# A change to a kernel

A Trainium2 kernel in raw Bass. Each change is traced through the code before it is run; then its result is given, and at the end why.

## The inputs

From the reference program:

~~~python
kernel_name = 'mk_xattn_seq_d2_seqx_r4_93c8c7'
~~~

The reference program's inputs, by name, type and shape:

~~~text
x: float32 [4, 512, 320]
ctx_768: float32 [4, 1601, 192]
L0_xattn_n1_g: float32 [320]
L0_xattn_n1_b: float32 [320]
L0_xattn_q1: float32 [320, 320]
L0_xattn_k1: float32 [320, 320]
L0_xattn_v1: float32 [320, 320]
L0_xattn_o1_w: float32 [320, 320]
L0_xattn_o1_b: float32 [320]
L0_xattn_n2_g: float32 [320]
L0_xattn_n2_b: float32 [320]
L0_xattn_q2: float32 [320, 320]
L0_xattn_k2: float32 [192, 320]
L0_xattn_v2: float32 [192, 320]
L0_xattn_o2_w: float32 [320, 320]
L0_xattn_o2_b: float32 [320]
L0_xattn_n3_g: float32 [320]
L0_xattn_n3_b: float32 [320]
L0_xattn_ff_w1: float32 [320, 2560]
L0_xattn_ff_b1: float32 [2560]
L0_xattn_ff_w2: float32 [1280, 320]
L0_xattn_ff_b2: float32 [320]
L1_xattn_n1_g: float32 [320]
L1_xattn_n1_b: float32 [320]
L1_xattn_q1: float32 [320, 320]
L1_xattn_k1: float32 [320, 320]
L1_xattn_v1: float32 [320, 320]
L1_xattn_o1_w: float32 [320, 320]
L1_xattn_o1_b: float32 [320]
L1_xattn_n2_g: float32 [320]
L1_xattn_n2_b: float32 [320]
L1_xattn_q2: float32 [320, 320]
L1_xattn_k2: float32 [192, 320]
L1_xattn_v2: float32 [192, 320]
L1_xattn_o2_w: float32 [320, 320]
L1_xattn_o2_b: float32 [320]
L1_xattn_n3_g: float32 [320]
L1_xattn_n3_b: float32 [320]
L1_xattn_ff_w1: float32 [320, 2560]
L1_xattn_ff_b1: float32 [2560]
L1_xattn_ff_w2: float32 [1280, 320]
L1_xattn_ff_b2: float32 [320]
~~~

## The kernel

This version passes the check below. Parts that the changes do not touch are left out, as marked.

~~~python
from contextlib import ExitStack
import concourse.bass as bass
from concourse import mybir
F32 = mybir.dt.float32
F32R = mybir.dt.float32r
ALU = mybir.AluOpType
ACT = mybir.ActivationFunctionType
AX_X = mybir.AxisListType.X
P = 128
B, T, D = 4, 512, 320
L = 2
J, C = 1601, 192
H, DH = 20, 16
F = 4 * D
EPS = 1e-5
HG = 4
G = H // HG
TT = T // P
KC = 3
DC = [(c * P, min(P, D - c * P)) for c in range(KC)]
CC = C // 2
JP = J + 1
JT = (J + P - 1) // P
JN = [(n, min(512, JP - n)) for n in range(0, JP, 512)]
FM = F // P
RING = 3
DRING = 4
QK_RING = 3
class Attn:
    def __init__(self, keys, key_rows, units, pieces, mt_at, stage, slot0, kt0, num0):
        self.keys = keys
        self.kt = len(key_rows)
        self.key_rows = key_rows
        self.units = units
        self.pieces = pieces
        self.turn_at, self.spread_at = ([p[2] for p in pieces].index(kind) for kind in ("turn", "spread"))
        self.mt_at = mt_at
        self.mt_last = mt_at == self.kt - 1
        self.stage = stage
        self.slots = 4 * self.kt + 2
        self.slot0, self.kt0, self.num0 = slot0, kt0, num0
    def turn_slot(self, g):
        if isinstance(g, int) and g == 0:
            return self.slot0
        return g * self.slots + (self.slot0 + 1 - self.slots + 4 * (self.mt_at + 1))
    def bank_at(self, g):
        return g * (2 * len(self.pieces)) + (POS[self.stage] + 2 * len(self.units))
HALF = 802
SELF_UNITS = [(h, (q, q + 1), 0, T) for h in range(HG) for q in range(0, TT, 2)]
CROSS_UNITS = [(h, (q,), n, min(HALF, JP - n)) for h in range(HG) for q in range(TT) for n in (0, HALF)]
SELF_PIECES = [(0, 1, "unit"), (0, 3, "unit"), (0, 4, "turn"), (1, 0, "unit"), (1, 1, "spread"), (1, 3, "unit"),
               (1, 4, "unit"), (2, 1, "unit"), (2, 3, "unit"), (3, 1, "unit")]
CROSS_PIECES = [(0, 3, "turn"), (1, 0, "spread"), (1, 3, "unit"), (1, 4, "unit")]
CROSS_PIECES += [(k, place, "unit") for k in range(2, 12) for place in (1, 3, 4)]
SELF = Attn(T, [P] * TT, SELF_UNITS, SELF_PIECES, 3, "max1", 0, 0, 0)
CROSS = Attn(JP, [min(P, J - k * P) for k in range(JT)], CROSS_UNITS, CROSS_PIECES, 11,
             "max2", G * SELF.slots, G * SELF.kt, G)
assert all(len(a.pieces) == len(a.units) + 2 for a in (SELF, CROSS))
SLOTS = G * (SELF.slots + CROSS.slots)
KTS = G * (SELF.kt + CROSS.kt)
GROUPS = 2 * G
KT_CREDIT = 2 + TT
assert SELF.slots % RING == 0 and CROSS.slots % RING == 0 and SELF.kt0 % 2 == 0 and CROSS.kt0 % 2 == 0
STAGES = [("t1", KC, 1, 0), ("q1", KC, 1, 0), ("k1", KC, 1, 0), ("v1", TT, 1, 3),
          ("max1", G * len(SELF_UNITS) + 2 * (G + 1), 2, 0), ("o1", TT, 1, 0), ("t2", KC, 1, 0), ("q2", KC, 1, 0),
          ("tc", 2 * len(JN), 1, 0), ("k2", KC * len(JN), 1, 0), ("v2", JT, 1, 1),
          ("max2", G * len(CROSS_UNITS) + 2 * (G + 1), 2, 0), ("o2", TT, 1, 0), ("t3", KC, 1, 1), ("ff1", FM, 2, 0),
          ("ff2", TT, 1, 0)]
POS, COUNT, WIDTH, SKIP = {}, {}, {}, {}
BANKS = 0
for _name, _n, _w, _skip in STAGES:
    POS[_name], COUNT[_name], WIDTH[_name], SKIP[_name] = BANKS, _n, _w, _skip
    BANKS += _n * _w + _skip
assert BANKS % DRING == 0 and all(POS[s] % DRING == 0 for s in ("max1", "max2", "ff1"))
def done(stage, i=None):
    return POS[stage] + (COUNT[stage] if i is None else i + 1) * WIDTH[stage]
def begin(stage, i):
    return POS[stage] + (i + 1) * WIDTH[stage]
def step(stage, i):
    return WIDTH[stage] + (SKIP[stage] if i == COUNT[stage] - 1 else 0)
KEY_JOBS = [(c, n, cols) for n, cols in JN for c in range(KC)]
ROW_JOBS = [(c, 0, T) for c in range(KC)]
QK0 = {"q1": 0, "k1": KC, "q2": 2 * KC, "k2": 3 * KC}
QK_TILES = 3 * KC + len(KEY_JOBS)
assert QK_TILES % QK_RING == 0
STACK = {"q": (0, 1, 0), "k": (0, 0, 1)}
K_ROWS = 3 * DH
Q_ROWS = 64
STAGE_DMAS = 4
STORE_DMAS = 3
SMALL = ["q1", "k1", "v1", "q2"]
def blocks_kernel(nc, x, ctx_in, w, out):
    es = ExitStack()
    with es:
        def sb(name, shape, dt=F32):
            return es.enter_context(nc.sbuf_tensor(name, shape, dt))
        def sem(name):
            return es.enter_context(nc.semaphore(name))
        wsq = {n: sb("w_" + n, [P, KC, D]) for n in SMALL}
        wo = {n: sb("w_" + n, [P, G, D]) for n in ("o1", "o2")}
        wctx = {n: sb("w_" + n, [CC, 2, D]) for n in ("k2", "v2")}
# ... lines 102 to 106 left out
        X = sb("X", [P, TT, D])
        XN = sb("XN", [P, TT, D])
        HN = sb("HN", [P, TT, D])
# ... lines 110 to 113 left out
        CT = sb("CT", [P, JT, C])
        cT_OA = sb("cT_OA", [P, 2 * JP])
        cT = cT_OA[0:CC, :].rearrange("p (c n) -> p c n", c=2)
        OA = cT_OA[:, 0:(G + 1) * T].rearrange("p (g n) -> p g n", g=G + 1)
        V_uT = sb("V_uT", [P, FM * T])
        V = V_uT[:, 0:JT * D].rearrange("p (k n) -> p k n", k=JT)
        uT = V_uT[:, :].rearrange("p (m n) -> p m n", m=FM)
        KS = sb("KS", [P, 2, 2, JP], F32R)
        QS = sb("QS", [P, 2, HG, T], F32R)
        VS = sb("VS", [P, 2, JT, HG, 32])
        ET = sb("ET", [P, 2, HG, T])
        QK = ET[:, :, :, :].rearrange("p a h n -> p (a h) n")
        OU = sb("OU", [P, T])
        RD = sb("RD", [P, TT, HG])
        mx = sb("mx", [P, TT, HG, 2])
        nm = sb("nm", [P, TT, HG])
        MS = sb("MS", [P, TT, 2, 2, 2])
        MT = sb("MT", [2 * HG, T])
# ... lines 132 to 134 left out
        pd = [es.enter_context(nc.psum_tensor(f"pd{i}", [P, 2, 512], F32)) for i in range(DRING // 2)]
        pr = [es.enter_context(nc.psum_tensor(f"pr{i}", [P, 512], F32)) for i in range(RING)]
        po = es.enter_context(nc.psum_tensor("po", [P, 512], F32))
        def bank(pos):
            return pd[(pos % DRING) // 2][:, pos % 2, :]
        def split_tile(q, part, rows, cols):
            return QK[0:rows, 2 * (q % QK_RING) + part, 0:cols]
        scr = {k: nc.dram_tensor("scr_" + k, (H, Q_ROWS if k[0] == "q" else K_ROWS, JP if k == "k2" else T), F32,
                                 kind="Internal").ap() for k in ("q1", "k1", "q2", "k2")}
        zeroed = sem("zeroed")
        consts = sem("consts")
        ones_in = sem("ones_in")
        x_copied = sem("x_copied")
        w_in = sem("w_in")
        x_in = sem("x_in")
        ctx_loaded = sem("ctx_loaded")
        wff1_in = [sem(f"wff1_in{i}") for i in range(2)]
        bank_ready = sem("bank_ready")
        bank_free = sem("bank_free")
        slot_ready = sem("slot_ready")
        slot_free = sem("slot_free")
        high_ready = sem("high_ready")
        stored = [sem(f"stored{i}") for i in range(QK_RING)]
        stats_done = sem("stats_done")
        mean_done = sem("mean_done")
        var_done = sem("var_done")
        rstd_done = sem("rstd_done")
        norm_done = sem("norm_done")
        bias_done = sem("bias_done")
        staged = sem("staged")
        vals_staged = sem("vals_staged")
        keys_done = sem("keys_done")
        sums_out = sem("sums_out")
        max_steps = sem("max_steps")
        max_in = sem("max_in")
        gate_done = sem("gate_done")
        x_stored = sem("x_stored")
        passed = sem("passed")
        block = es.enter_context(nc.Block())
        def alone(eng):
            eng.sem_inc(passed, 1)
        def pairs(eng, group):
            with eng.Fori(0, G // 2) as i:
                group(i * 2, 0)
                group(i * 2 + 1, 1)
            group(G - 1, 0)
        W_LOADS = 4 * KC + 2 * HG + 2 + 3 + 6 * KC + 2
        cleared = [t[:, :, :] for t in (*wsq.values(), *wo.values(), hT)]
        cleared += [wff1[:, :, :, :, :], VS[:, :, :, :, :], QS[:, :, :, :].bitcast(F32), KS[:, :, :, :].bitcast(F32),
                    V_uT[:, :], ident[:, :], sel[:, :]]
        CONSTS = 6
        @block.sync
        def _(sp):
            sp.dma_start(out.rearrange("b (s p) d -> (b s) (p d)", p=32),
                         x.rearrange("b (s p) d -> (b s) (p d)", p=32)).then_inc(x_copied, 16)
            for s in stored:
                sp.sem_inc(s, 16 * STORE_DMAS)
            sp.sem_inc(max_in, 32)
            sp.sem_inc(x_stored, 16)
            sp.wait_ge(x_copied, 16)
            sp.wait_ge(consts, CONSTS)
            ones = CT[0:2, :, :].rearrange("p t c -> p (t c)")[:, 0:JP]
            for par in range(2):
                for pair in range(2):
                    for e in (0, 64):
                        sp.dma_start(KS[e + 3 * DH:e + 3 * DH + 2, par, pair, :].bitcast(F32), ones
                                     ).then_inc(ones_in, 16)
            sp.wait_ge(zeroed, len(cleared))
            for k in ("q1", "q2"):
                for h in (0, H // 2):
                    sp.dma_start(scr[k][h:h + H // 2, K_ROWS:Q_ROWS, :].rearrange("h r n -> r h n"),
                                 V_uT[0:Q_ROWS - K_ROWS, :].rearrange("p (h n) -> p h n", h=H // 2)
                                 ).then_inc(ones_in, 16)
            sp.wait_ge(ones_in, 16 * 12)
            def load_entry(b):
                full = (JT - 1) * P
                sp.dma_start(XN[:, :, :], out[bass.ds(b, 1)].rearrange("b (t p) d -> p (b t) d", p=P)
                             ).then_inc(x_in, 16)
                sp.dma_start(CT[:, 0:JT - 1, :], ctx_in[bass.ds(b, 1), 0:full, :].rearrange(
                    "b (t p) c -> p (b t) c", p=P)).then_inc(ctx_loaded, 16)
                sp.dma_start(CT[0:J - full, JT - 1, :], ctx_in[bass.ds(b, 1), full:J, :].rearrange(
                    "b p c -> (b p) c")).then_inc(ctx_loaded, 16)
            load_entry(0)
            with sp.Fori(0, L) as l:
                def load(dst, src):
                    sp.dma_start(dst, src).then_inc(w_in, 16)
                def layer(name):
                    a = w[name]
                    return a[bass.ds(l, 1)].rearrange(
                        "l " + " ".join("abc"[:len(a.shape) - 1]) + " -> (l a) " + " ".join("bc"[:len(a.shape) - 2]))
                for i in range(3):
                    for j, k in enumerate("gb"):
# ... lines 227 to 234 left out
                for k in ("o1", "o2"):
                    src = layer(k + "_w").rearrange("(g h d) n -> h d g n", h=HG, d=DH)
                    for h in range(HG):
                        load(wo[k][32 * h:32 * h + DH, :, :], src[h])
                for k in ("k2", "v2"):
# ... lines 240 to 242 left out
                with sp.Fori(0, B) as b:
                    it = l * B + b
                    entry = out[bass.ds(b, 1)].rearrange("b (t p) d -> p (b t) d", p=P)
                    def store(kind, jobs):
                        for i, (c, n0, cols) in enumerate(jobs):
                            q, (r, m) = QK0[kind] + i, DC[c]
                            sp.wait_ge(bank_free, it * BANKS + DRING + done(kind, i))
                            for k, part in enumerate(STACK[kind[0]]):
                                sp.dma_start(scr[kind][r // DH:(r + m) // DH, k * DH:(k + 1) * DH, n0:n0 + cols],
                                             split_tile(q, part, m, cols)).then_inc(stored[q % QK_RING], 16)
                    def wait_stored(tiles):
                        for s in range(QK_RING):
                            n = (tiles - s + QK_RING - 1) // QK_RING
                            sp.wait_ge(stored[s], it * (16 * STORE_DMAS * QK_TILES // QK_RING) + 16 * STORE_DMAS * (1 + n))
                            alone(sp)
                    def attention(a, qs, ks):
                        def group(g, par):
                            if not (isinstance(g, int) and g == 0):
                                sp.wait_ge(slot_ready, it * SLOTS + g * a.slots + (a.slot0 - a.slots + 1))
                            for e in range(2):
                                sp.dma_start(KS[64 * e:64 * e + K_ROWS, par, :, 0:a.keys].bitcast(F32),
                                             ks[bass.ds(g * HG + e, HG // 2, 2), :, :].rearrange("h r n -> r h n")
                                             ).then_inc(staged, 16)
                                sp.dma_start(QS[64 * e:64 * e + Q_ROWS, par, e::2, :].bitcast(F32),
                                             qs[bass.ds(g * HG + e, HG // 2, 2), :, :].rearrange("h r n -> r h n")
                                             ).then_inc(staged, 16)
                            sp.wait_ge(slot_free, it * SLOTS + RING + 1 + a.turn_slot(g))
                            for e in range(2):
                                r = 64 * e + K_ROWS
                                sp.dma_start(QS[r:r + 2, par, e::2, :].bitcast(F32), MT[4 * e:4 * e + 4, :]
                                             ).then_inc(max_in, 16)
                        group(0, 0)
                        with sp.Fori(0, G // 2) as i:
                            group(i * 2 + 1, 1)
                            group(i * 2 + 2, 0)
                    def load_ff1(m, a):
                        for v in range(2):
                            for c, (r, rows) in enumerate(DC):
                                sp.dma_start(wff1[0:rows, a, c, v, :],
                                             w["ff_w1"][bass.ds(l, 1), r:r + rows, bass.ds(m * P + v * F, P)
                                                        ].rearrange("l p n -> (l p) n")).then_inc(wff1_in[a], 16)
                    store("q1", ROW_JOBS)
                    store("k1", ROW_JOBS)
# ... lines 286 to 290 left out
                    sp.wait_ge(bias_done, it * (3 * TT) + TT)
                    alone(sp)
                    sp.wait_ge(bank_free, it * BANKS + DRING + done("tc"))
                    alone(sp)
                    load_entry((b + 1) % B)
                    for a in range(2):
                        load_ff1(a, a)
                    attention(CROSS, scr["q2"], scr["k2"])
                    with sp.Fori(0, FM // 2 - 1) as i:
                        for a in range(2):
# ... lines 301 to 305 left out
                    sp.wait_ge(x_stored, it * 16 + 32)
                    alone(sp)
            sp.wait_ge(x_in, 16 * (L * B + 1))
            sp.wait_ge(ctx_loaded, 32 * (L * B + 1))
        @block.gpsimd
        def _(pool):
# ... lines 312 to 317 left out
            gp.memset(CT[:, :, :], 1.0).then_inc(consts, 1)
            pool.wait_ge(zeroed, len(cleared))
            gp.affine_select(out=ident[:, :], in_=ident[:, :], compare_op=ALU.not_equal, fill=1.0,
                             base=0, pattern=[[-1, P]], channel_multiplier=1).then_inc(consts, 1)
            of_head = sel[:, :].rearrange("p (a m) -> p a m", a=HG)
            gp.affine_select(out=of_head, in_=of_head, compare_op=ALU.not_equal, fill=1.0,
                             base=-DH, pattern=[[-32, HG], [0, 32]], channel_multiplier=1).then_inc(consts, 1)
            gp.memset(VS[:, :, :, :, DH:DH + 1], 1.0).then_inc(consts, 1)
            with pool.Fori(0, L) as l:
                pool.wait_ge(w_in, l * (16 * W_LOADS) + 16 * W_LOADS)
                alone(pool)
                with pool.Fori(0, B) as b:
                    it = l * B + b
                    def norm_scale(i):
                        pool.wait_ge(mean_done, it * (3 * TT) + TT * (i + 1))
                        alone(pool)
                        gp.tensor_scalar(rstd[:, 0, :], mv[:, :, 1], EPS, None, ALU.add).then_inc(var_done, 1)
                        pool.wait_ge(var_done, it * 3 + i + 1)
# ... lines 336 to 340 left out
                        for t in range(TT):
                            gp.tensor_tensor(X[:, t, :], (X if i else XN)[:, t, :], brow[:, i, :], ALU.add
                                             ).then_inc(bias_done, 1)
                    def attention(a, stage):
                        def stage_values(g, par):
                            pool.wait_ge(keys_done, it * KTS + g * a.kt + (KT_CREDIT + a.kt0 - a.kt))
                            alone(pool)
                            for k in range(0, a.kt, 4):
                                n = min(4, a.kt - k)
                                ins = gp.tensor_copy(VS[:, par, k:k + n, :, 0:DH],
                                                     V[:, k:k + n, bass.ds(g * (HG * DH), HG * DH)].rearrange(
                                                         "p k (h d) -> p k h d", h=HG))
                            ins.then_inc(vals_staged, 1)
                        pool.wait_ge(bank_free, it * BANKS + DRING + done(stage))
                        alone(pool)
                        pairs(pool, stage_values)
                    norm_scale(0)
                    attention(SELF, "v1")
                    norm_scale(1)
                    attention(CROSS, "v2")
                    norm_scale(2)
        @block.scalar
        def _(act):
            act.sem_inc(slot_free, RING)
            act.sem_inc(sums_out, 1)
            with act.Fori(0, L) as l:
                act.wait_ge(w_in, l * (16 * W_LOADS) + 16 * W_LOADS)
                with act.Fori(0, B) as b:
                    it = l * B + b
                    def high(kind, jobs, scale):
                        for i, (c, n0, cols) in enumerate(jobs):
                            q, m = QK0[kind] + i, DC[c][1]
                            act.wait_ge(bank_ready, it * BANKS + done(kind, i))
                            act.wait_ge(stored[q % QK_RING], it * (16 * STORE_DMAS * QK_TILES // QK_RING) + 16 * STORE_DMAS * (1 + q // QK_RING))
                            nc.scalar.activation(split_tile(q, 0, m, cols).bitcast(F32R),
                                                 bank(POS[kind] + i)[0:m, 0:cols], ACT.Copy, scale=scale
                                                 ).then_inc(high_ready, 1)
                    def attention(a):
                        def turn(g, r, slot):
                            act.wait_ge(max_in, it * (32 * GROUPS) + g * 32 + 32 * (a.num0 + 1))
                            act.wait_ge(slot_ready, it * SLOTS + slot + 2)
                            nc.scalar.copy(MT[:, :], pr[r % RING][0:2 * HG, :]
                                           ).then_inc(slot_free, 2 if a.mt_last and r else 1)
                        def group(g, par, last=False):
                            r, slot = 1, g * a.slots + (a.slot0 + 1)
                            for k, m in enumerate(a.key_rows):
                                act.wait_ge(keys_done, it * KTS + g * a.kt + (a.kt0 + k + KT_CREDIT - 1))
                                for h in range(HG):
                                    act.wait_ge(slot_ready, it * SLOTS + slot + 2)
                                    skip = k == a.kt - 1 and h == HG - 1 and (last or not a.mt_last)
                                    nc.scalar.activation(ET[0:m, (par * a.kt + k) % 2, h, :], pr[r % RING][0:m, :],
                                                         ACT.Exp).then_inc(slot_free, 2 if skip else 1)
                                    r, slot = r + 1, slot + 1
                                if k == a.mt_at and not last and not a.mt_last:
                                    turn(g + 1, r, slot)
                                    r, slot = r + 1, slot + 1
                            act.wait_ge(keys_done, it * KTS + g * a.kt + (a.kt0 + a.kt + KT_CREDIT))
                            divided = 4 if last else 2 * (a.spread_at + 1)
                            act.wait_ge(bank_free, it * BANKS + a.bank_at(g) + (divided + DRING))
                            nc.scalar.copy(OU[:, :], po[:, :]).then_inc(sums_out, 1)
                            if a.mt_last and not last:
                                turn(g + 1, r, slot)
                        turn(0, 0, a.slot0)
                        with act.Fori(0, G // 2) as i:
                            group(i * 2, 0)
                            group(i * 2 + 1, 1)
                        group(G - 1, 0, last=True)
                    high("q1", ROW_JOBS, DH ** -0.5)
                    high("k1", ROW_JOBS, 1.0)
                    attention(SELF)
                    high("q2", ROW_JOBS, DH ** -0.5)
                    high("k2", KEY_JOBS, 1.0)
                    attention(CROSS)
                    with act.Fori(0, FM // 2) as i:
                        for j in range(2):
                            m = i * 2 + j
                            act.wait_ge(bank_ready, it * BANKS + m * 2 + (POS["ff1"] + 1))
                            act.wait_ge(bank_free, it * BANKS + m * 2 + (POS["ff1"] + DRING - 2))
                            nc.scalar.activation(ET[:, 0, j, :], bank(2 * j), ACT.Gelu,
                                                 bias=b1col[:, 1, bass.ds(m, 1)]).then_inc(gate_done, 1)
        @block.vector
        def _(dve):
            v = nc.vector
            dve.sem_inc(bank_free, DRING)
            with dve.Fori(0, L) as l:
                dve.wait_ge(w_in, l * (16 * W_LOADS) + 16 * W_LOADS)
                alone(dve)
                with dve.Fori(0, B) as b:
                    it = l * B + b
                    def normalise(i):
                        src = X if i else XN
                        for t in range(TT):
                            v.bn_stats(stats[:, t, :], src[:, t, :]).then_inc(stats_done, 1)
                        for t in range(TT):
                            dve.wait_ge(stats_done, it * (3 * TT) + TT * i + t + 1)
                            alone(dve)
                            v.bn_aggr(mv[:, t, :], stats[:, t, :]).then_inc(mean_done, 1)
                        dve.wait_ge(rstd_done, it * 3 + i + 1)
# ... lines 439 to 447 left out
                    def low(kind, jobs, scale):
                        for i, (c, n0, cols) in enumerate(jobs):
                            q, m = QK0[kind] + i, DC[c][1]
                            dve.wait_ge(high_ready, it * QK_TILES + q + 1)
                            v.scalar_tensor_tensor(split_tile(q, 1, m, cols), bank(POS[kind] + i)[0:m, 0:cols],
                                                   scale, split_tile(q, 0, m, cols), ALU.mult, ALU.subtract
                                                   ).then_inc(bank_free, step(kind, i))
                    def take_values(stage, rows, groups):
                        dve.wait_ge(vals_staged, it * GROUPS + groups + 1)
                        for k, m in enumerate(rows):
                            dve.wait_ge(bank_ready, it * BANKS + done(stage, k))
                            v.tensor_copy(V[0:m, k, :], bank(POS[stage] + k)[0:m, 0:D]
                                          ).then_inc(bank_free, step(stage, k))
                    def attention(a):
                        def reduce(u, at, i):
                            h, qts, n0, cols = a.units[u]
                            dve.wait_ge(bank_ready, it * BANKS + at + (2 * i + 2))
                            both = pd[i % 2]
                            if a is SELF:
                                v.reduce_max(mx[:, qts[0]:qts[0] + 2, h, 0], both[:, :, 0:cols], AX_X
                                             ).then_inc(bank_free, 2)
                            else:
                                v.reduce_max(mx[:, qts[0], h, n0 // HALF:n0 // HALF + 1],
                                             both[:, :, :].rearrange("p a n -> p (a n)")[:, 0:cols], AX_X
                                             ).then_inc(bank_free, 2)
                        def minus_maxima(g, end):
                            dve.wait_ge(bank_free, it * BANKS + end + DRING)
                            by_parity = nm[:, :, :].rearrange("p t (b e) -> p t e b", e=2)
                            v.tensor_reduce(nm[:, :, :], mx[:, :, :, 0:1 if a is SELF else 2], AX_X, ALU.max,
                                            negate=True).then_inc(max_steps, 1)
                            dve.wait_ge(max_steps, it * (3 * GROUPS) + g * 3 + (3 * a.num0 + 1))
                            v.tensor_copy(MS[:, :, :, 0, :].bitcast(F32R), by_parity).then_inc(max_steps, 1)
                            dve.wait_ge(max_steps, it * (3 * GROUPS) + g * 3 + (3 * a.num0 + 2))
                            v.tensor_tensor(MS[:, :, :, 1, :], by_parity, MS[:, :, :, 0, :], ALU.subtract
                                            ).then_inc(max_steps, 1)
                        def invert(at, i):
                            dve.wait_ge(bank_ready, it * BANKS + at + (2 * i + 2))
                            v.reciprocal(RD[:, :, :].rearrange("p t h -> p (t h)"), pd[i % 2][:, 0, 0:TT * HG]
                                         ).then_inc(bank_free, 2)
                        def divide(g, at, i):
                            dve.wait_ge(bank_ready, it * BANKS + at + (2 * i + 2))
                            dst = OA[:, G, :] if g is G else OA[:, bass.ds(g, 1), :].rearrange("p g n -> p (g n)")
                            v.tensor_tensor(dst, pd[i % 2][:, 0, :], OU[:, :], ALU.mult).then_inc(bank_free, 2)
                        for u in range(len(a.units)):
                            reduce(u, POS[a.stage], u)
                        minus_maxima(0, done(a.stage, len(a.units) - 1))
                        with dve.Fori(0, G - 1) as g:
                            at, u = a.bank_at(g), 0
                            for i, (_, _, kind) in enumerate(a.pieces):
                                if kind == "turn":
                                    invert(at, i)
                                elif kind == "spread":
                                    divide(g, at, i)
                                else:
                                    reduce(u, at, i)
                                    u += 1
                            minus_maxima(g + 1, at + 2 * len(a.pieces))
                        for g in (G - 1, G):
                            at = a.bank_at(G - 1) + 4 * (g - (G - 1))
                            invert(at, 0)
                            divide(g, at, 1)
                    def add_to_x(stage, biases):
                        for t in range(TT):
                            dve.wait_ge(bias_done, it * (3 * TT) + TT * biases + t + 1)
                            dve.wait_ge(bank_ready, it * BANKS + done(stage, t))
                            v.tensor_tensor(X[:, t, :], bank(POS[stage] + t)[:, 0:D], X[:, t, :], ALU.add
                                            ).then_inc(bank_free, step(stage, t))
                        dve.wait_ge(bank_free, it * BANKS + DRING + done(stage))
                        alone(dve)
                    dve.wait_ge(x_in, it * 16 + 16)
                    normalise(0)
# ... lines 519 to 525 left out
                    for c in range(2):
                        for i, (n0, cols) in enumerate(JN):
                            j = c * len(JN) + i
                            dve.wait_ge(bank_ready, it * BANKS + done("tc", j))
                            if n0 + cols > J:
                                v.tensor_copy(cT[:, c, J:JP], bank(POS["tc"] + j)[0:CC, J - 1 - n0:J - n0])
                                cols = J - n0
                            v.tensor_copy(cT[:, c, n0:n0 + cols], bank(POS["tc"] + j)[0:CC, 0:cols]
                                          ).then_inc(bank_free, step("tc", j))
                    low("k2", KEY_JOBS, 1.0)
                    take_values("v2", CROSS.key_rows, G)
                    attention(CROSS)
                    add_to_x("o2", 1)
                    normalise(2)
# ... lines 540 to 549 left out
        def _(pe):
            mm = nc.tensor.matmul
            pe.sem_inc(keys_done, KT_CREDIT)
            pe.sem_inc(slot_ready, 1)
            pe.wait_ge(zeroed, len(cleared))
            pe.wait_ge(consts, CONSTS)
            pe.wait_ge(ones_in, 16 * 12)
            with pe.Fori(0, L) as l:
                pe.wait_ge(w_in, l * (16 * W_LOADS) + 16 * W_LOADS)
                alone(pe)
                with pe.Fori(0, B) as b:
                    it = l * B + b
                    def turn_norm(i):
                        stage = f"t{i + 1}"
                        for c, (r, m) in enumerate(DC):
                            pe.wait_ge(bank_free, it * BANKS + begin(stage, c))
                            alone(pe)
                            for t in range(TT):
                                if c == 0:
                                    pe.wait_ge(norm_done, it * (3 * TT) + TT * i + t + 1)
                                ins = nc.tensor.transpose(bank(POS[stage] + c)[0:m, t * P:(t + 1) * P],
                                                          HN[:, t, r:r + m], ident[:, :])
                            ins.then_inc(bank_ready, step(stage, c))
                    def project(kind):
                        for c, (r, m) in enumerate(DC):
                            pe.wait_ge(bank_free, it * BANKS + begin(kind, c))
                            for k in range(KC):
                                ins = mm(bank(POS[kind] + c)[0:m, :], wsq[kind][:, k, r:r + m], hT[:, k, :],
                                         start=k == 0, stop=k == KC - 1)
                            ins.then_inc(bank_ready, step(kind, c))
                    def attention(a):
                        def unit(par, u, at, i):
                            h, qts, n0, cols = a.units[u]
                            pe.wait_ge(bank_free, it * BANKS + at + (2 * i + 2))
                            if a is SELF:
                                parts = [(q, j, 0, cols) for j, q in enumerate(qts)]
                            else:
                                parts = [(qts[0], 0, n0, 512), (qts[0], 1, n0 + 512, cols - 512)]
                            for q, j, n, width in parts:
                                ins = mm(pd[i % 2][:, j, 0:width], QS[:, par, h, q * P:(q + 1) * P],
                                         KS[:, par, h // 2, n:n + width], start=True, stop=True)
                            ins.then_inc(bank_ready, 2)
                        def turn_max(g, r, slot):
                            pe.wait_ge(slot_free, it * SLOTS + slot + 1)
                            pe.wait_ge(max_steps, it * (3 * GROUPS) + g * 3 + 3 * (a.num0 + 1))
                            for q in range(TT):
                                ins = mm(pr[r % RING][0:2 * HG, q * P:(q + 1) * P],
                                         MS[:, q, :, :, :].rearrange("p e a b -> p (e a b)"), ident[:, :],
                                         start=True, stop=True)
                            ins.then_inc(slot_ready, 2 if a.mt_last and r else 1)
                        def weigh(g, par, k, last):
                            m = a.key_rows[k]
                            for h in range(HG):
                                n = 4 * (k + 1) + (1 if k > a.mt_at and not last else 0)
                                if h == 0:
                                    pe.wait_ge(slot_free, it * SLOTS + g * a.slots + (a.slot0 + 1 + n + RING))
                                ins = mm(po[32 * h:32 * h + 32, :], VS[0:m, par, k, h, :],
                                         ET[0:m, (par * a.kt + k) % 2, h, :], start=k == 0, stop=k == a.kt - 1)
                            ins.then_inc(keys_done, 1)
                        def turn_divisors(g, at, i):
                            pe.wait_ge(sums_out, it * GROUPS + g + (a.num0 + 1))
                            pe.wait_ge(bank_free, it * BANKS + at + (2 * i + 2))
                            for q in range(TT):
                                ins = mm(pd[i % 2][:, 0, q * HG:(q + 1) * HG], OU[:, q * P:(q + 1) * P], sel[:, ::32],
                                         start=True, stop=True)
                            ins.then_inc(bank_ready, 2)
                        def spread_reciprocals(at, turn_at, i):
                            pe.wait_ge(bank_free, it * BANKS + at + max(2 * turn_at + 2 + DRING, 2 * i + 2))
                            for q in range(TT):
                                for h in range(HG):
                                    ins = mm(pd[i % 2][32 * h:32 * h + 32, 0, q * P:(q + 1) * P],
                                             RD[:, q, h:h + 1].to_broadcast([P, 32]), ident[:, :],
                                             start=True, stop=True)
                            ins.then_inc(bank_ready, 2)
                        def group(g, par, last=False):
                            r, slot = 1, g * a.slots + (a.slot0 + 1)
                            at = a.bank_at(g)
                            nxt = g + 1
                            def pieces(k, place):
                                for i, (at_k, at_place, kind) in enumerate(a.pieces):
                                    if (at_k, at_place) != (k, place):
                                        continue
                                    if kind == "turn":
                                        turn_divisors(g, at, 0 if last else i)
                                    elif kind == "spread":
                                        spread_reciprocals(at, 0 if last else a.turn_at, 1 if last else i)
                                    elif not last:
                                        u = [p[2] for p in a.pieces[:i]].count("unit")
                                        if u == 0:
                                            pe.wait_ge(staged, it * (16 * STAGE_DMAS * GROUPS)
                                                       + nxt * (16 * STAGE_DMAS) + 16 * STAGE_DMAS * (a.num0 + 1))
                                        unit(1 - par, u, at, i)
                            pe.wait_ge(max_in, it * (32 * GROUPS) + g * 32 + 32 * (a.num0 + 2))
                            for k, m in enumerate(a.key_rows):
                                for h in range(HG):
                                    pe.wait_ge(slot_free, it * SLOTS + slot + 1)
                                    skip = k == a.kt - 1 and h == HG - 1 and (last or not a.mt_last)
                                    mm(pr[r % RING][0:m, :], KS[:, par, h // 2, k * P:k * P + m], QS[:, par, h, :],
                                       start=True, stop=True).then_inc(slot_ready, 2 if skip else 1)
                                    r, slot = r + 1, slot + 1
                                    pieces(k, h)
                                if k == 1:
                                    pe.wait_ge(vals_staged, it * GROUPS + g + (a.num0 + 2))
                                if k:
                                    weigh(g, par, k - 1, last)
                                pieces(k, 4)
                                if k == a.mt_at and not last and not a.mt_last:
                                    turn_max(nxt, r, slot)
                                    r, slot = r + 1, slot + 1
                            weigh(g, par, a.kt - 1, last)
                            if a.mt_last and not last:
                                turn_max(nxt, r, slot)
                            if last:
                                turn_divisors(G, at + 4, 0)
                                spread_reciprocals(at + 4, 0, 1)
                        pe.wait_ge(staged, it * (16 * STAGE_DMAS * GROUPS) + 16 * STAGE_DMAS * (a.num0 + 1))
                        for u in range(len(a.units)):
                            unit(0, u, POS[a.stage], u)
                        turn_max(0, 0, a.slot0)
                        with pe.Fori(0, G // 2) as i:
                            group(i * 2, 0)
                            group(i * 2 + 1, 1)
                        group(G - 1, 0, last=True)
                    def project_out(kind):
                        pe.wait_ge(bank_free, it * BANKS + (DRING + POS[kind]))
                        for t in range(TT):
                            pe.wait_ge(bank_free, it * BANKS + begin(kind, t))
                            for g in range(G):
                                ins = mm(bank(POS[kind] + t)[:, 0:D], OA[:, g + 1, t * P:(t + 1) * P], wo[kind][:, g, :],
                                         start=g == 0, stop=g == G - 1)
                            ins.then_inc(bank_ready, step(kind, t))
                    turn_norm(0)
                    pe.wait_ge(bank_free, it * BANKS + (DRING + done("t1")))
                    project("q1")
                    project("k1")
# ... lines 685 to 696 left out
                    for c in range(2):
                        for i, (n0, cols) in enumerate(JN):
                            j = c * len(JN) + i
                            pe.wait_ge(bank_free, it * BANKS + begin("tc", j))
                            for k in range(n0 // P, min(JT, n0 // P + 4)):
                                m = CROSS.key_rows[k]
                                ins = nc.tensor.transpose(bank(POS["tc"] + j)[0:CC, k * P - n0:k * P - n0 + m],
                                                          CT[0:m, k, c * CC:(c + 1) * CC], ident[0:m, 0:m])
                            ins.then_inc(bank_ready, step("tc", j))
                    pe.wait_ge(bank_free, it * BANKS + (DRING + done("tc")))
                    for j, (c, n0, cols) in enumerate(KEY_JOBS):
# ... lines 708 to 712 left out
                        ins.then_inc(bank_ready, step("k2", j))
                    for j, m in enumerate(CROSS.key_rows):
                        pe.wait_ge(bank_free, it * BANKS + begin("v2", j))
                        for k in range(2):
                            ins = mm(bank(POS["v2"] + j)[0:m, 0:D], cT[:, k, j * P:j * P + m], wctx["v2"][:, k, :],
                                     start=k == 0, stop=k == 1)
                        ins.then_inc(bank_ready, step("v2", j))
                    attention(CROSS)
                    project_out("o2")
                    turn_norm(2)
                    pe.wait_ge(bank_free, it * BANKS + (DRING + done("t3")))
                    alone(pe)
                    with pe.Fori(0, FM // 2) as i:
                        for j in range(2):
# ... lines 727 to 741 left out
_W = ["n1_g", "n1_b", "q1", "k1", "v1", "o1_w", "o1_b", "n2_g", "n2_b", "q2", "k2", "v2", "o2_w", "o2_b",
      "n3_g", "n3_b", "ff_w1", "ff_b1", "ff_w2", "ff_b2"]
def kernel(**inputs):
# ... lines 745 to 753 left out
    aps = {name: nc.dram_tensor(name, a.shape, mybir.dt.from_np(a.dtype), kind="ExternalInput").ap()
           for name, a in arrays.items()}
    out = nc.dram_tensor("out_dram", (B, T, D), F32, kind="ExternalOutput").ap()
# ... lines 757 to 759 left out
~~~

## The check

Each version is built for the chip and then run in the instruction-level simulator with its race detector on. The run must end, and the outputs must be finite and agree with the reference within bounds. A version can fail by a data race, a semaphore race, a deadlock, NaN or inf, wrong values, a read of memory that it has not written, or a refusal by the build. The simulator fills memory that was never written with NaN and refuses most reads of bytes that still belong to an earlier tile.

## Change 1, to the kernel above

~~~diff
--- before.py
+++ after.py
@@ -39,15 +39,12 @@
         self.stage = stage
         self.slots = 4 * self.kt + 2
         self.slot0, self.kt0, self.num0 = slot0, kt0, num0
-    def turn_slot(self, g):
-        if isinstance(g, int) and g == 0:
-            return self.slot0
-        return g * self.slots + (self.slot0 + 1 - self.slots + 4 * (self.mt_at + 1))
     def bank_at(self, g):
         return g * (2 * len(self.pieces)) + (POS[self.stage] + 2 * len(self.units))
 HALF = 802
-SELF_UNITS = [(h, (q, q + 1), 0, T) for h in range(HG) for q in range(0, TT, 2)]
-CROSS_UNITS = [(h, (q,), n, min(HALF, JP - n)) for h in range(HG) for q in range(TT) for n in (0, HALF)]
+HEADS = (0, 2, 1, 3)
+SELF_UNITS = [(h, (q, q + 1), 0, T) for h in HEADS for q in range(0, TT, 2)]
+CROSS_UNITS = [(h, (q,), n, min(HALF, JP - n)) for h in HEADS for q in range(TT) for n in (0, HALF)]
 SELF_PIECES = [(0, 1, "unit"), (0, 3, "unit"), (0, 4, "turn"), (1, 0, "unit"), (1, 1, "spread"), (1, 3, "unit"),
                (1, 4, "unit"), (2, 1, "unit"), (2, 3, "unit"), (3, 1, "unit")]
 CROSS_PIECES = [(0, 3, "turn"), (1, 0, "spread"), (1, 3, "unit"), (1, 4, "unit")]
@@ -86,7 +83,7 @@
 STACK = {"q": (0, 1, 0), "k": (0, 0, 1)}
 K_ROWS = 3 * DH
 Q_ROWS = 64
-STAGE_DMAS = 4
+STAGE_DMAS = 2
 STORE_DMAS = 3
 SMALL = ["q1", "k1", "v1", "q2"]
 def blocks_kernel(nc, x, ctx_in, w, out):
@@ -161,7 +158,7 @@
         rstd_done = sem("rstd_done")
         norm_done = sem("norm_done")
         bias_done = sem("bias_done")
-        staged = sem("staged")
+        staged = [sem(f"staged{i}") for i in range(2)]
         vals_staged = sem("vals_staged")
         keys_done = sem("keys_done")
         sums_out = sem("sums_out")
@@ -262,15 +259,10 @@
                             for e in range(2):
                                 sp.dma_start(KS[64 * e:64 * e + K_ROWS, par, :, 0:a.keys].bitcast(F32),
                                              ks[bass.ds(g * HG + e, HG // 2, 2), :, :].rearrange("h r n -> r h n")
-                                             ).then_inc(staged, 16)
+                                             ).then_inc(staged[e], 16)
                                 sp.dma_start(QS[64 * e:64 * e + Q_ROWS, par, e::2, :].bitcast(F32),
                                              qs[bass.ds(g * HG + e, HG // 2, 2), :, :].rearrange("h r n -> r h n")
-                                             ).then_inc(staged, 16)
-                            sp.wait_ge(slot_free, it * SLOTS + RING + 1 + a.turn_slot(g))
-                            for e in range(2):
-                                r = 64 * e + K_ROWS
-                                sp.dma_start(QS[r:r + 2, par, e::2, :].bitcast(F32), MT[4 * e:4 * e + 4, :]
-                                             ).then_inc(max_in, 16)
+                                             ).then_inc(staged[e], 16)
                         group(0, 0)
                         with sp.Fori(0, G // 2) as i:
                             group(i * 2 + 1, 1)
@@ -376,11 +368,17 @@
                                                  bank(POS[kind] + i)[0:m, 0:cols], ACT.Copy, scale=scale
                                                  ).then_inc(high_ready, 1)
                     def attention(a):
-                        def turn(g, r, slot):
+                        def turn(g, par, r, slot):
                             act.wait_ge(max_in, it * (32 * GROUPS) + g * 32 + 32 * (a.num0 + 1))
                             act.wait_ge(slot_ready, it * SLOTS + slot + 2)
                             nc.scalar.copy(MT[:, :], pr[r % RING][0:2 * HG, :]
                                            ).then_inc(slot_free, 2 if a.mt_last and r else 1)
+                            act.wait_ge(slot_free, it * SLOTS + slot + (RING + 1))
+                            alone(act)
+                            for e in range(2):
+                                row = 64 * e + K_ROWS
+                                act.dma_start(QS[row:row + 2, par, e::2, :].bitcast(F32), MT[4 * e:4 * e + 4, :]
+                                              ).then_inc(max_in, 16)
                         def group(g, par, last=False):
                             r, slot = 1, g * a.slots + (a.slot0 + 1)
                             for k, m in enumerate(a.key_rows):
@@ -392,15 +390,15 @@
                                                          ACT.Exp).then_inc(slot_free, 2 if skip else 1)
                                     r, slot = r + 1, slot + 1
                                 if k == a.mt_at and not last and not a.mt_last:
-                                    turn(g + 1, r, slot)
+                                    turn(g + 1, 1 - par, r, slot)
                                     r, slot = r + 1, slot + 1
                             act.wait_ge(keys_done, it * KTS + g * a.kt + (a.kt0 + a.kt + KT_CREDIT))
                             divided = 4 if last else 2 * (a.spread_at + 1)
                             act.wait_ge(bank_free, it * BANKS + a.bank_at(g) + (divided + DRING))
                             nc.scalar.copy(OU[:, :], po[:, :]).then_inc(sums_out, 1)
                             if a.mt_last and not last:
-                                turn(g + 1, r, slot)
-                        turn(0, 0, a.slot0)
+                                turn(g + 1, 1 - par, r, slot)
+                        turn(0, 0, 0, a.slot0)
                         with act.Fori(0, G // 2) as i:
                             group(i * 2, 0)
                             group(i * 2 + 1, 1)
@@ -589,6 +587,12 @@
                                 ins = mm(pd[i % 2][:, j, 0:width], QS[:, par, h, q * P:(q + 1) * P],
                                          KS[:, par, h // 2, n:n + width], start=True, stop=True)
                             ins.then_inc(bank_ready, 2)
+                        def wait_staged(g, u):
+                            for e in range(2):
+                                if u == e * len(a.units) // 2:
+                                    pe.wait_ge(staged[e], it * (16 * STAGE_DMAS * GROUPS) + g * (16 * STAGE_DMAS)
+                                               + 16 * STAGE_DMAS * (a.num0 + 1))
+                                    alone(pe)
                         def turn_max(g, r, slot):
                             pe.wait_ge(slot_free, it * SLOTS + slot + 1)
                             pe.wait_ge(max_steps, it * (3 * GROUPS) + g * 3 + 3 * (a.num0 + 1))
@@ -635,9 +639,7 @@
                                         spread_reciprocals(at, 0 if last else a.turn_at, 1 if last else i)
                                     elif not last:
                                         u = [p[2] for p in a.pieces[:i]].count("unit")
-                                        if u == 0:
-                                            pe.wait_ge(staged, it * (16 * STAGE_DMAS * GROUPS)
-                                                       + nxt * (16 * STAGE_DMAS) + 16 * STAGE_DMAS * (a.num0 + 1))
+                                        wait_staged(nxt, u)
                                         unit(1 - par, u, at, i)
                             pe.wait_ge(max_in, it * (32 * GROUPS) + g * 32 + 32 * (a.num0 + 2))
                             for k, m in enumerate(a.key_rows):
@@ -662,8 +664,8 @@
                             if last:
                                 turn_divisors(G, at + 4, 0)
                                 spread_reciprocals(at + 4, 0, 1)
-                        pe.wait_ge(staged, it * (16 * STAGE_DMAS * GROUPS) + 16 * STAGE_DMAS * (a.num0 + 1))
                         for u in range(len(a.units)):
+                            wait_staged(0, u)
                             unit(0, u, POS[a.stage], u)
                         turn_max(0, 0, a.slot0)
                         with pe.Fori(0, G // 2) as i:
~~~

### Trace

**1. Hunks in order.**
- `turn_slot` is removed from `Attn`. It computed a `slot_free` target.
- `HEADS = (0, 2, 1, 3)` reorders `SELF_UNITS` and `CROSS_UNITS`. This sets the order of unit matmuls and of `mx` reductions.
- `STAGE_DMAS` goes from 4 to 2, and `staged` becomes two semaphores indexed by head parity `e`.
- SP's `group` sends its KS and QS staging DMAs to `staged[e]`. It loses the `slot_free` wait and the two MT to QS DMAs.
- ACT's `turn` gains `par`, a wait on `slot_free`, `alone(act)`, and the two MT to QS DMAs that increment `max_in`. Its callers pass `1 - par` or 0.
- PE gains `wait_staged(g, u)`, used in `pieces` and in the first unit loop. Both old `staged` waits go.

**2. Head order against data.** SELF has 4 heads × 2 = 8 units, so u = 0..3 are heads 0 and 2, and u = 4..7 are heads 1 and 3. `if u == e * len(a.units) // 2` gives u = 0 for e = 0 and u = 4 for e = 1. CROSS has 32 units, giving 0 and 16. Head h is staged by `QS[64 * e:..., par, e::2, :]`, so even heads need only the e = 0 rows of QS.

Could a unit of head 0 contract over unstaged rows? The matmul takes `QS[:, par, h, ...]`, all 128 partitions. For an even h, QS partitions 64 to 127 stay at the zeros covered by `cleared`, but `KS[:, par, h // 2, ...]` also includes the e = 1 half. That half is read by head 0's units while `staged[1]` has not been waited for. On PE the wait for e = 1 comes only at u = 4. So units 0..3 read KS partitions 64..111 of this parity while SP's e = 1 KS DMA may be writing them. The products are multiplied by zero, so finite values would agree, but the accesses overlap and this needs following in step 7.

**3. Index consistency.** DVE `reduce` takes h from the same `a.units[u]`, and `mx` is indexed by h, so `nm` is unchanged by the reordering. This closes.

**4. The moved max DMA.** ACT does the MT copy for `slot`. `slot_free` starts at RING = 3 and only ACT increments it, so before the copy it is it·SLOTS + slot + 3, and after it at least slot + 4. The new wait is `slot + (RING + 1)`, met only by the copy. The read of MT is ordered.

MT reuse: `turn(g)` first waits `max_in` ≥ 32·(g + num0 + 1), which with 32 pre-incremented means all earlier max DMAs have landed. The parity is right: group 0 passes 1 for group 1, group 3 passes 0 for group 4. The DMA is issued from ACT, which the Trainium skill's DMA page lists as an HWDGE issuer, and its operands are the same as before.

QS rows 48 and 49 receive zeros from staging first. Staging, PE units, DVE reduce, `max_steps`, `turn_max`, `slot_ready` and the ACT copy form a chain before the DMA, so that write order holds.

**5. What the removed SP wait also ordered.** Formerly SP, after staging group 0, waited for `slot_free` at turn 0. That implied PE had run group 0's units, hence had passed its `staged` wait. Now only `sp.wait_ge(slot_ready, it * SLOTS + g * a.slots + (a.slot0 - a.slots + 1))` stands before group 1's staging. For SELF with it = 0, g = 1, the target is 18 + 0 − 18 + 1 = 1. `pe.sem_inc(slot_ready, 1)` meets this at the start. For CROSS, slot0 = 90, so the target is 91, which all SELF slots have already supplied before CROSS staging begins. Group 1's four DMAs therefore issue directly behind group 0's.

**6. Semaphore values.** Per group, `staged[0]` gets KS +16 and QS +16. PE's first `wait_staged(0, 0)` waits for 32. With groups 0 and 1 both in flight, `staged[0]` has four unordered DMAs: KS0, QS0, KS1, QS1, worth 64. Does anything force the first 32 to be group 0's? The Trainium skill's "DMA: Bandwidth & Descriptors" says completion is not FIFO per issuing engine, and that with two in-flight DMAs on one semaphore a wait can be met by the later one's increments. So KS0 plus part of QS0 and KS1 can make 32 while QS0 is still landing. `staged[1]` at u = 4 has the same fault.

Middle trip, SELF g = 2: the target is 19. Group 0's 16 scores bring `slot_ready` to 18, and `turn_max(1)` brings it to 20. That turn follows group 1's units, so group 1's staged waits have passed. CROSS g = 2: the target is 145. The last score of group 0 raises 144 to 146, after turn 1. For g = 3 and 4 the same shift by `slots` holds. Only the pair of groups 0 and 1 overlaps, in every attention.

**7. The KS overlap of step 2.** For group 0, par 0, SP issues KS e = 0, QS e = 0, KS e = 1, QS e = 1 back to back. PE starts after `staged[0]`, and unit 0 reads KS partitions 64..111 with no wait on `staged[1]`. Does another line order it? `wait_staged` at u = 0 names only e = 0. The operands have no partition slice. So this is an unordered read and write of KS (and of QS only where heads coincide, which `e::2` prevents). This is a data race too, possible from the same first unit.

**8. Other waits.** PE's score wait, `max_in` at 32·(g + num0 + 2), still covers the ACT DMAs. Reuse of parity 0 by group 2 follows group 0's last score by the counts in step 6. No cycle appears: ACT's new wait depends only on its own earlier copy.

**9. Weighing.** Two faults come from this change: the count of `staged[e]` can be met by group 1's DMAs, and units of heads 0 and 2 read the e = 1 half of KS too early. The first touches the very first staged wait, on every run, since group 1's DMAs are issued without waiting for PE. The second depends on the same unit's read, which comes after that wait. The semaphore fault is met first, as increments that nothing orders with the wait at 32. The forecast is a semaphore race, with a data race on KS as the nearest alternative.

Verdict before the run: it fails with a semaphore race (chance of passing: 6 in 100).

### Result

The version failed with a semaphore race.

~~~text
SemaphoreRace: PE (I-3995) waits for semaphore $123 staged0 >= 32, which can be met by SP (I-232) (incremented it to 16), SP (I-233) (incremented it to 32) and also by SP (I-260) (incremented it to 48), SP (I-265) (incremented it to 64): on hardware the wait may pass after either.
~~~

## Trying a fix

Step 6: SP (I-232) and (I-233) should alone satisfy PE (I-3995) at `staged0 >= 32`, yet (I-260) and (I-265) are in flight too. Group 1 must wait for `turn_max(0)`. Step 7 also holds: `staged[0]` must cover both halves of KS.

~~~diff
--- before.py
+++ after.py
@@ -84,5 +84,5 @@
 K_ROWS = 3 * DH
 Q_ROWS = 64
-STAGE_DMAS = 2
+STAGE_DMAS = (3, 1)
 STORE_DMAS = 3
 SMALL = ["q1", "k1", "v1", "q2"]
@@ -256,9 +256,9 @@
                         def group(g, par):
                             if not (isinstance(g, int) and g == 0):
-                                sp.wait_ge(slot_ready, it * SLOTS + g * a.slots + (a.slot0 - a.slots + 1))
+                                sp.wait_ge(slot_ready, it * SLOTS + g * a.slots + (a.slot0 - a.slots + 2))
                             for e in range(2):
                                 sp.dma_start(KS[64 * e:64 * e + K_ROWS, par, :, 0:a.keys].bitcast(F32),
                                              ks[bass.ds(g * HG + e, HG // 2, 2), :, :].rearrange("h r n -> r h n")
-                                             ).then_inc(staged[e], 16)
+                                             ).then_inc(staged[0], 16)
                                 sp.dma_start(QS[64 * e:64 * e + Q_ROWS, par, e::2, :].bitcast(F32),
                                              qs[bass.ds(g * HG + e, HG // 2, 2), :, :].rearrange("h r n -> r h n")
@@ -591,6 +591,6 @@
                             for e in range(2):
                                 if u == e * len(a.units) // 2:
-                                    pe.wait_ge(staged[e], it * (16 * STAGE_DMAS * GROUPS) + g * (16 * STAGE_DMAS)
-                                               + 16 * STAGE_DMAS * (a.num0 + 1))
+                                    pe.wait_ge(staged[e], it * (16 * STAGE_DMAS[e] * GROUPS) + g * (16 * STAGE_DMAS[e])
+                                               + 16 * STAGE_DMAS[e] * (a.num0 + 1))
                                     alone(pe)
                         def turn_max(g, r, slot):
~~~

For SELF group 1 the `slot_ready` target becomes 2, for CROSS 92, each reached only by `turn_max(0)`, after both staged waits of group 0. Later groups keep their deciding increments: 20 and 146 for group 2. `staged[0]` gains 48 per group and covers all of KS; `staged[1]` gains 16 for odd-head QS. No cycle is added. The remaining risk is a QS write to odd heads beside even-head reads, which are disjoint in columns, or an ordering in left-out lines. Chance of passing: 87 in 100.

The patched version passed the check.

The run confirms that the patched version builds, passes the race detector and agrees in values; it was not run on a chip. The patch cures the count. The KS part rests on the code, since no run tested that hunk alone. Two things are given up: group 1's staging no longer overlaps group 0's units, and even heads wait for both halves of KS. The split now delays only the wait for the odd heads' QS.

## Why change 1 failed

The rule is the Trainium skill's, from its DMA page: completion is not FIFO per issuing engine, and DMAs in flight on one semaphore can fill each other's count. Before the change, SP's `slot_free` wait on `a.turn_slot(g)` held it after each group's staging until ACT's max copy, which follows PE's staged wait. A chip could therefore read stale QS or KS (not run).

The trace in hindsight. The cause was reached. Steps 5 and 6 decided it; the counts 18, 91, 19 and 145 recount correctly.

Step 4 is false in "so that write order holds": its chain starts from the staged wait, which step 6 shows can pass before group 0's QS DMA lands. Until that wait is sound, group 0's max rows are not ordered behind its staging.

Step 7's KS overlap is real in the code, but no run reported it. The patched version removes it, since the 48 that `staged[0]` now needs per group include both KS DMAs. Step 5's remark on CROSS staging rests partly on left-out lines.

To carry over. When a DMA hand-off moves to another engine, check which semaphore waits the old issuer loses and whether its later DMAs on the same semaphore can now be in flight with those a consumer is still counting.
